# A change to a kernel

A Trainium2 kernel in raw Bass. Each change is traced through the code before it is run; then its result is given, and at the end why.

## The inputs

From the reference program:

~~~python
kernel_name = 'mk_adj_resnorm_d1_adj_r2_81a51c'
_drawn_inputs = setup_inputs
def setup_inputs(seed: int=0):
    np.random.seed(seed)
    _w = jnp.asarray
    def _rec_inputs():
        import jax
        import jax.numpy as jnp
        _gk = jax.random.key(seed)
        x = -0.006082 + 1.001 * jax.random.normal(jax.random.fold_in(_gk, 1), (4096, 64), jnp.float32)
        _w = (1.0 + jnp.arange(4096, dtype=jnp.float32)) ** (-0.5)
        _w = _w / _w.mean()
        _pij = jnp.clip(0.00195312 * _w[:, None] * _w[None, :], 0.0, 1.0)
        _a = jax.random.uniform(jax.random.fold_in(_gk, 2), (4096, 4096)) < _pij
        adj = _a.astype(jnp.int32)
        return (x, adj)
    x, adj = _rec_inputs()
    def _L0_gnn_setup():
        import jax, jax.numpy as jnp
        import numpy as np
        ALPHA = 0.2
        NEG_INF = -9000000000000000.0
        key = jax.random.key(seed)
        k1, k2, k3, k4 = jax.random.split(key, 4)
        N, F_IN, F_OUT = (512, 64, 64)
        h = jax.random.normal(k1, (N, F_IN), dtype=jnp.float32)
        adj = jax.random.randint(k2, (N, N), 0, 2, dtype=jnp.int32)
        lim_W = 1.414 * np.sqrt(6.0 / (F_IN + F_OUT))
        W = jax.random.uniform(k3, (F_IN, F_OUT), minval=-lim_W, maxval=lim_W, dtype=jnp.float32)
        lim_a = 1.414 * np.sqrt(6.0 / (2 * F_OUT + 1))
        a = jax.random.uniform(k4, (2 * F_OUT, 1), minval=-lim_a, maxval=lim_a, dtype=jnp.float32)
        return {'h': h, 'adj': adj, 'W': W, 'a': a}
    _L0_gnn_all = _L0_gnn_setup()
    _L0_gnn_in = {k: v for k, v in _L0_gnn_all.items() if k in ('W', 'a')}
    del _L0_gnn_all
    return {'x': x, 'adj': adj, 'L0_gnn_W': _L0_gnn_in['W'], 'L0_gnn_a': _L0_gnn_in['a']}
def setup_inputs(seed=0):
    import zlib
    import numpy as np
    out = dict(_drawn_inputs(seed))
    spreads = {}
    factors = {}
    for name, (base, spread) in spreads.items():
        noise = np.random.default_rng([zlib.crc32(name.encode()), seed]).standard_normal(out[name].shape)
        drawn = base * np.exp(spread * noise) if base else spread * noise
        out[name] = jnp.asarray(drawn.astype(out[name].dtype))
    for name, factor in factors.items():
        out[name] = (out[name] * factor).astype(out[name].dtype)
    return out
~~~

## The kernel

This version passes the check below. Lines that stand in the diff are not repeated here, as marked.

~~~python
import concourse.bass as bass
from concourse import mybir
from contextlib import ExitStack
F32 = mybir.dt.float32
BF16 = mybir.dt.bfloat16
I32 = mybir.dt.int32
ALU = mybir.AluOpType
ACT = mybir.ActivationFunctionType
AX_X = mybir.AxisListType.X
# ... lines 10 to 59 stand in the diff
        def sem(name):
# ... lines 61 to 71 stand in the diff
        ident = sb("ident", [P, P])
        g_edge = sb("g_edge", [P, 1])
        g_top = sb("g_top", [1, 1])
        g_max = sb("g_max", [P, 1])
        bias_q = sb("bias_q", [P, 1])
        bias_f = sb("bias_f", [P, 1])
        gt = sb("gt", [P, JT, SQUARE])
# ... lines 79 to 105 stand in the diff
        xn_landed = sem("xn_landed")
        adj_landed = [sem(f"adj_landed{s}") for s in range(RING)]
        consts_ready = sem("consts_ready")
        ident_ready = sem("ident_ready")
        wa_ready = sem("wa_ready")
        wa2_ready = sem("wa2_ready")
        wa1_ready = sem("wa1_ready")
        g_ready = sem("g_ready")
        gt_ready = sem("gt_ready")
        wh_ready = sem("wh_ready")
        wh_turned = sem("wh_turned")
        edge_ready = sem("edge_ready")
        edge_turned = sem("edge_turned")
        top_ready = sem("top_ready")
        top_spread = sem("top_spread")
        g_max_ready = sem("g_max_ready")
        biases_ready = sem("biases_ready")
        q_ready = sem("q_ready")
        v_den_ready = sem("v_den_ready")
        v_ready = sem("v_ready")
        v_high_ready = sem("v_high_ready")
        f_ready = sem("f_ready")
        r_exp = sem("r_exp")
        r_ready = sem("r_ready")
# ... lines 130 to 200 stand in the diff
                act.wait_ge(adj_landed[slot], 16 * landed)
# ... lines 202 to 222 stand in the diff
            act.wait_ge(biases_ready, 2)
            act.wait_ge(gt_ready, 2)
# ... lines 225 to 316 stand in the diff
                dve.tensor_scalar(r[:, cols], r[:, cols], 1.0, None, ALU.min).then_inc(r_ready, 1)
            def turn_wh(half, part):
                dve.wait_ge(wh_ready, 2 * half + part + 1)
                dve.transpose(v[:, half * JH:(half + 1) * JH, part * SQUARE:(part + 1) * SQUARE],
# ... lines 321 to 330 stand in the diff
            for half in range(2):
                dve.transpose(gt[:, half * JH:(half + 1) * JH, :],
                              ps[:, SPARE[half], :].rearrange("p (t s) -> p t s", s=SQUARE)).then_inc(gt_ready, 1)
                if half == 0:
                    dve.wait_ge(edge_turned, 1)
                    dve.reduce_max(g_top[:, :], ps[0:1, SMALL, 0:P], AX_X).then_inc(top_ready, 1)
            dve.wait_ge(top_spread, 1)
            dve.tensor_copy(g_max[:, :], ps[:, SMALL, P:P + 1]).then_inc(g_max_ready, 1)
            dve.wait_ge(g_max_ready, 1)
            dve.tensor_scalar(bias_q[:, :], g_max[:, :], -(1 - SLOPE), None, ALU.mult).then_inc(biases_ready, 1)
            dve.tensor_scalar(bias_f[:, :], g_max[:, :], -SLOPE, None, ALU.mult).then_inc(biases_ready, 1)
            turn_wh(0, 0)
            turn_wh(0, 1)
            dve.wait_ge(v_den_ready, 1)
# ... lines 345 to 416 stand in the diff
            pe.wait_ge(wa1_ready, 1)
            pe.wait_ge(edge_ready, 1)
            pe.matmul(ps[0:1, SMALL, 0:P], g_edge[:, :], ident[:, :], start=True, stop=True)\
              .then_inc(edge_turned, 1)
            make_f(0)
            pe.wait_ge(top_ready, 1)
            pe.matmul(ps[:, SMALL, P:P + 1], ones[0:1, :], g_top[:, :], start=True, stop=True)\
              .then_inc(top_spread, 1)
            make_f(1)
            make_f(2)
            pe.wait_ge(g_max_ready, 1)
# ... lines 428 to 499 stand in the diff
~~~

## The check

Each version is built for the chip and then run in the instruction-level simulator with its race detector on. The run must end, and the outputs must be finite and agree with the reference within bounds. A version can fail by a data race, a semaphore race, a deadlock, NaN or inf, wrong values, a read of memory that it has not written, or a refusal by the build. The simulator fills memory that was never written with NaN and refuses most reads of bytes that still belong to an earlier tile. The race detector takes semaphore waits and drains, with what follows from them, as order. Queue order serves between TensorE's matmuls and transposes, except in the row-tile case below; on another engine it does not order a compute instruction's write after an earlier compute instruction's read, whatever the distance. It also counts as data races, when nothing orders them, two engines on one PSUM bank and 32-partition quadrant, reads included; two matmuls from different row tiles of one tiling mode into one bank and quadrant; and two Pool instructions in which different Q7 cores both read or both write the same 16 partitions, the cores being counted from each operand's start partition. A wait on an engine's compute instruction covers its earlier compute instructions. Most reads of SBUF or PSUM bytes last written under another tensor's name are refused, padding included.

## Change 1, to the kernel above

~~~diff
--- before.py
+++ after.py
@@ -10,50 +10,39 @@
 P = 128
 SLOPE = 0.2
 EPS = 1e-5
-WIDTHS = (2048, 1536, 512)
+BLOCKS = 2
 SQUARE = 32
 QUARTERS = P // SQUARE
 BANK = 512
-WIDEST = max(WIDTHS)
+BLOCK = QUARTERS * BANK
+TILES = BLOCK // P
+PARTS = 2
+PT = TILES // PARTS
 RING = 8
 MASKS = 4
 PROBS = 4
-DVE_STEPS = 15
-POOL_STEPS = 6
 SETS = ((0, 1, 2), (3, 4, 5))
 SPARE = (6, 7)
-TURN_AT = (None, 2, 0)
-ATTEND_AT = (None, 4, 1)
-RESIDUAL_AT = (None, 7, 3)
-SQUARES_AT = (None, 10, 5)
-EXP_AT = (None, 8, 3)
-STORE_AT = (None, 15, 7)
-def load_plan(n_nodes):
-    plan, base, first = [], 0, 0
-    for width in WIDTHS:
-        per = WIDEST // width
-        loads = n_nodes // P // per
-        plan.append((base, width, per, first, loads))
-        base, first = base + width, first + loads
-    assert base == n_nodes
-    return plan
-def gat_layer(nc, xt, xn, w, wt, a, adj, out):
-    D = w.shape[0]
+TURN_AT = (2, 3)
+X_EXP_AT = (6, 8)
+SQUARES_AT = (10, 12)
+EXP_AT = (8, 9)
+SQ_AT = (11, 13)
+STORE_AT = (14, 15)
+def gat_layer(nc, xt, xn, weights_in, adj, out):
+    D = 64
     N = 2 * xt.shape[1]
-    LOADS = adj.shape[0]
-    PLAN = load_plan(N)
-    BLOCKS = len(PLAN)
-    JT = N // P
+    LOADS = adj.shape[1]
+    JT = LOADS
     JH = JT // 2
     V = D + SQUARE
     FC = N // BANK
-    F_FIRST = PLAN[0][1] // BANK
-    TILES = WIDEST // P
     F_BANKS = (0, 1, 2, 3) + SPARE * 2
     WH_BANKS = ((4, 5), SPARE)
+    CONSTS = 5
     SMALL = 3
-    assert 2 * D == P and 2 * SQUARE == D and N // 2 == QUARTERS * BANK and FC == len(F_BANKS)
-    assert F_FIRST == 4 and LOADS % RING == 0 and RING % MASKS == 0 and RING % PROBS == 0
+    assert 2 * D == P and 2 * SQUARE == D and N == BLOCKS * BLOCK and FC == len(F_BANKS)
+    assert LOADS % RING == 0 and RING % MASKS == 0 and RING % PROBS == 0 and LOADS >= 2 * RING
     with ExitStack() as ctx:
         def sb(name, shape, dt=F32):
             return ctx.enter_context(nc.sbuf_tensor(name, shape, dt))
@@ -61,11 +50,13 @@
             return ctx.enter_context(nc.semaphore(name))
         xt_s = sb("xt_s", [P, N // 2])
         xn_s = sb("xn_s", [P, N // P * D])
-        wt_s = sb("wt_s", [D, P])
-        a_s = sb("a_s", [D, 2])
-        w_s = sb("w_s", [P, D])
-        wa1 = sb("wa1", [P, P])
-        wa2 = sb("wa2", [P, SQUARE])
+        weights_s = sb("weights_s", [P, 2 * D + P + 2])
+        w_s = (weights_s[:, 0:D], weights_s[:, D:2 * D])
+        wt_s = weights_s[0:D, 2 * D:2 * D + P]
+        a_s = weights_s[0:D, 2 * D + P:2 * D + P + 2]
+        half_ones = sb("half_ones", [P, 2, P])
+        wa1 = sb("wa1", [P, 2, P])
+        wa2 = sb("wa2", [P, 2, SQUARE])
         x_sum = sb("x_sum", [P, 1])
         x_sums = sb("x_sums", [P, P])
         ones = sb("ones", [P, P])
@@ -79,27 +70,28 @@
         q = sb("q", [P, JT])
         v = sb("v", [P, JT, V])
         r = sb("r", [P, N])
-        sum_wh = sb("sum_wh", [P, D])
-        ring = sb("ring", [P, RING, WIDEST], I32)
-        mask = sb("mask", [P, MASKS, WIDEST], BF16)
-        probs = sb("probs", [P, PROBS, WIDEST])
-        h_s = sb("h_s", [P, TILES * D])
-        den_s = sb("den_s", [P, TILES * SQUARE])
-        iso = sb("iso", [P, TILES])
-        den = sb("den", [P, TILES])
-        rden = sb("rden", [P, TILES])
-        iso_n = sb("iso_n", [P, TILES])
-        iso_sq_s = sb("iso_sq_s", [P, TILES * D])
-        neg_cent_s = sb("neg_cent_s", [P, TILES * D])
-        exp_s = sb("exp_s", [P, TILES * D])
-        res_s = sb("res_s", [P, TILES * D])
-        row_sum = sb("row_sum", [P, TILES])
-        mean = sb("mean", [P, TILES])
-        sq_sum = sb("sq_sum", [P, TILES])
-        var = sb("var", [P, TILES])
-        minus_half = sb("minus_half", [P, TILES])
-        rstd = sb("rstd", [P, TILES])
-        y_s = sb("y_s", [P, TILES * D])
+        mean_wh = sb("mean_wh", [P, D])
+        exp_wh = sb("exp_wh", [P, D])
+        edgeless_elu = sb("edgeless_elu", [P, D])
+        ring = sb("ring", [P, RING, BLOCK], I32)
+        mask = sb("mask", [P, MASKS, BLOCK], BF16)
+        probs = sb("probs", [P, PROBS, BLOCK])
+        h_s = sb("h_s", [P, PARTS, PT, D])
+        den_s = sb("den_s", [P, PARTS, PT, SQUARE])
+        iso = sb("iso", [P, PARTS, PT])
+        den = sb("den", [P, PARTS, PT])
+        rden = sb("rden", [P, PARTS, PT])
+        xe_s = sb("xe_s", [P, PARTS, PT, D])
+        exp_s = sb("exp_s", [P, PARTS, PT, D])
+        res_s = sb("res_s", [P, PARTS, PT, D])
+        row_sum = sb("row_sum", [P, PARTS, PT])
+        mean = sb("mean", [P, PARTS, PT])
+        cent_s = sb("cent_s", [P, PARTS, PT, D])
+        sq_s = sb("sq_s", [P, PARTS, PT, D])
+        sq_sum = sb("sq_sum", [P, PARTS, PT])
+        var = sb("var", [P, PARTS, PT])
+        minus_half = sb("minus_half", [P, PT])
+        rstd = sb("rstd", [P, PARTS, PT])
         ps = ctx.enter_context(nc.psum_tensor("ps", [P, 8, BANK], F32))
         w_landed = sem("w_landed")
         xt_landed = sem("xt_landed")
@@ -130,71 +122,84 @@
         x_sum_ready = sem("x_sum_ready")
         x_sums_ready = sem("x_sums_ready")
         sum_wh_summed = sem("sum_wh_summed")
-        sum_wh_ready = sem("sum_wh_ready")
+        mean_wh_ready = sem("mean_wh_ready")
+        exp_wh_ready = sem("exp_wh_ready")
+        edgeless_steps = sem("edgeless_steps")
+        xn_lowered = sem("xn_lowered")
         mask_ready = sem("mask_ready")
         probs_ready = sem("probs_ready")
         probs_used = sem("probs_used")
-        elu_ready = sem("elu_ready")
-        dve_epi = sem("dve_epi")
-        pool_epi = sem("pool_epi")
-        y_stored = sem("y_stored")
-        (TURN_DEN, TURN_LOW, TURN_HIGH, ISO, NUM_ISO, RDEN, H, H_ALL, H_NEG, X_EXP, RES, ROW_SUM, MEAN,
-         SQ_SUM, VAR) = range(1, DVE_STEPS + 1)
-        ISO_N, H_ISO, CENT, SQ, RSTD, Y = range(1, POOL_STEPS + 1)
-        def flat(buf, b):
-            return buf[:, 0:PLAN[b][1] // P * D]
-        def tiled(buf, b):
-            return flat(buf, b).rearrange("p (t d) -> p t d", d=D)
-        def of(per_tile, b):
-            return per_tile[:, 0:PLAN[b][1] // P]
-        def over_cols(per_tile, b):
-            tiles = PLAN[b][1] // P
-            return per_tile[:, 0:tiles].unsqueeze(2).to_broadcast([P, tiles, D])
-        def x_cols(b):
-            base, width = PLAN[b][:2]
-            return slice(base // P * D, (base + width) // P * D)
+        dve_epi = [sem(f"dve_epi{p}") for p in range(PARTS)]
+        pool_epi = [sem(f"pool_epi{p}") for p in range(PARTS)]
+        h_exp_ready = [sem(f"h_exp_ready{p}") for p in range(PARTS)]
+        sq_ready = [sem(f"sq_ready{p}") for p in range(PARTS)]
+        y_ready = [sem(f"y_ready{p}") for p in range(PARTS)]
+        y_stored = [sem(f"y_stored{p}") for p in range(PARTS)]
+        TURN_DEN, ISO, DEN, RDEN, TURN_LOW, TURN_HIGH, H, X_EXP, RES, ROW_SUM, MEAN, CENT, SQ_SUM, VAR = range(1, 15)
+        DVE_STEPS = VAR
+        ISO_ELU, XE, RSTD = range(1, 4)
+        POOL_STEPS = RSTD
+        def flat(buf, p):
+            return buf[:, p, :, :].rearrange("p t d -> p (t d)")
+        def over_cols(per_tile):
+            return per_tile.unsqueeze(2).to_broadcast([P, PT, D])
+        def x_cols(b, p):
+            at = (b * TILES + p * PT) * D
+            return slice(at, at + PT * D)
+        adj_all = adj.rearrange("b n p i -> (b n) p i")
         block = ctx.enter_context(nc.Block())
         @block.sync
         def _(sp):
+            sp.dma_start(weights_s[:, :], weights_in).then_inc(w_landed, 16)
             sp.dma_start(xt_s[:, :], xt).then_inc(xt_landed, 16)
             for k in range(RING):
-                sp.dma_start(ring[:, k, :], adj[k]).then_inc(adj_landed[k], 16)
+                sp.dma_start(ring[:, k, :], adj[0, k]).then_inc(adj_landed[k], 16)
             sp.dma_start(xn_s[:, :], xn).then_inc(xn_landed, 16)
-            with sp.Fori(1, LOADS // RING) as turn:
+            with sp.Fori(1, BLOCKS * LOADS // RING) as turn:
                 for k in range(RING):
                     sp.wait_ge(mask_ready, (turn - 1) * RING + k + 1)
-                    sp.dma_start(ring[:, k, :], adj[turn * RING + k]).then_inc(adj_landed[k], 16)
+                    sp.dma_start(ring[:, k, :], adj_all[turn * RING + k]).then_inc(adj_landed[k], 16)
         @block.gpsimd
         def _(pool):
+            pool.memset(half_ones[:, :, :], 0.0).then_inc(consts_ready, 1)
             pool.memset(ones[:, :], 1.0).then_inc(consts_ready, 1)
             pool.memset(minus_half[:, :], -0.5).then_inc(consts_ready, 1)
-            pool.wait_ge(consts_ready, 2)
+            pool.wait_ge(consts_ready, 3)
+            pool.memset(half_ones[0:D, 0, :], 1.0).then_inc(consts_ready, 1)
+            pool.wait_ge(consts_ready, 4)
+            pool.memset(half_ones[D:P, 1, :], 1.0).then_inc(consts_ready, 1)
+            pool.wait_ge(consts_ready, CONSTS)
             pool.affine_select(out=ident[:, :], in_=ones[:, :], compare_op=ALU.is_equal, fill=0.0, base=0,
                                pattern=[[-1, P]], channel_multiplier=1).then_inc(ident_ready, 1)
             pool.wait_ge(v_den_ready, 2)
             pool.wait_ge(wh_turned, 4)
             pool.tensor_tensor(v[:, JH:JT, 0:D], v[:, JH:JT, 0:D], v[:, JH:JT, D:D + 1].to_broadcast([P, JH, D]),
                                ALU.mult).then_inc(v_high_ready, 1)
-            pool.wait_ge(sum_wh_ready, 1)
+            def extend_x(b, p):
+                if b:
+                    pool.wait_ge(dve_epi[p], (b - 1) * DVE_STEPS + X_EXP)
+                pool.wait_ge(dve_epi[p], b * DVE_STEPS + ISO)
+                pool.tensor_tensor(xe_s[:, p, :, :], edgeless_elu[:, :].unsqueeze(1).to_broadcast([P, PT, D]),
+                                   over_cols(iso[:, p, :]), ALU.mult).then_inc(pool_epi[p], 1)
+                pool.wait_ge(pool_epi[p], b * POOL_STEPS + ISO_ELU)
+                pool.tensor_tensor(flat(xe_s, p), flat(xe_s, p), xn_s[:, x_cols(b, p)], ALU.add)\
+                    .then_inc(pool_epi[p], 1)
+            def invert_deviation(b, p):
+                pool.wait_ge(dve_epi[p], b * DVE_STEPS + VAR)
+                pool.tensor_tensor(rstd[:, p, :], var[:, p, :], minus_half[:, :], ALU.pow).then_inc(pool_epi[p], 1)
+            def scale_rows(b, p):
+                pool.wait_ge(pool_epi[p], b * POOL_STEPS + RSTD)
+                pool.tensor_tensor(cent_s[:, p, :, :], cent_s[:, p, :, :], over_cols(rstd[:, p, :]), ALU.mult)\
+                    .then_inc(y_ready[p], 1)
+            pool.wait_ge(edgeless_steps, 2)
+            pool.wait_ge(xn_lowered, 1)
             for b in range(BLOCKS):
-                dve_past, pool_past = b * DVE_STEPS, b * POOL_STEPS
-                iso_h, cent, sq = tiled(iso_sq_s, b), tiled(neg_cent_s, b), tiled(iso_sq_s, b)
-                pool.wait_ge(dve_epi, dve_past + RDEN)
-                pool.tensor_tensor(of(iso_n, b), of(iso, b), of(rden, b), ALU.mult).then_inc(pool_epi, 1)
-                pool.wait_ge(pool_epi, pool_past + ISO_N)
-                pool.tensor_tensor(iso_h, sum_wh[:, :].unsqueeze(1).to_broadcast(list(iso_h.shape)),
-                                   over_cols(iso_n, b), ALU.mult).then_inc(pool_epi, 1)
-                pool.wait_ge(dve_epi, dve_past + MEAN)
-                pool.tensor_tensor(cent, tiled(res_s, b), over_cols(mean, b), ALU.subtract)\
-                    .then_inc(pool_epi, 1)
-                pool.wait_ge(pool_epi, pool_past + CENT)
-                pool.tensor_tensor(sq, cent, cent, ALU.mult).then_inc(pool_epi, 1)
-                pool.wait_ge(dve_epi, dve_past + VAR)
-                pool.tensor_tensor(of(rstd, b), of(var, b), of(minus_half, b), ALU.pow).then_inc(pool_epi, 1)
-                pool.wait_ge(pool_epi, pool_past + RSTD)
-                if b:
-                    pool.wait_ge(y_stored, 16 * b)
-                pool.tensor_tensor(tiled(y_s, b), cent, over_cols(rstd, b), ALU.mult).then_inc(pool_epi, 1)
+                for p in range(PARTS):
+                    extend_x(b, p)
+                for p in range(PARTS):
+                    invert_deviation(b, p)
+                    if b < BLOCKS - 1:
+                        scale_rows(b, p)
         @block.scalar
         def _(act):
             def make_mask(n, slot, landed, slot_used):
@@ -202,21 +207,19 @@
                 if slot_used:
                     act.wait_ge(probs_ready, n - MASKS + 1)
                 act.activation(mask[:, slot % MASKS, :], ring[:, slot, :], ACT.Relu).then_inc(mask_ready, 1)
-            def elu_exp(b):
-                act.wait_ge(dve_epi, b * DVE_STEPS + H_NEG)
-                act.activation(flat(exp_s, b), flat(neg_cent_s, b), ACT.Exp).then_inc(elu_ready, 1)
-            def store(b):
-                act.wait_ge(pool_epi, b * POOL_STEPS + Y)
-                act.dma_start(out[:, x_cols(b)], flat(y_s, b)).then_inc(y_stored, 16)
+            def exp_h(b, p):
+                act.wait_ge(dve_epi[p], b * DVE_STEPS + H)
+                act.activation(flat(exp_s, p), flat(h_s, p), ACT.Exp).then_inc(h_exp_ready[p], 1)
+            def square(b, p):
+                act.wait_ge(dve_epi[p], b * DVE_STEPS + CENT)
+                act.activation(flat(sq_s, p), flat(cent_s, p), ACT.Square).then_inc(sq_ready[p], 1)
+            def store(b, p):
+                act.wait_ge(y_ready[p], b + 1)
+                act.dma_start(out[:, x_cols(b, p)], flat(cent_s, p)).then_inc(y_stored[p], 16)
             def r_chunk(c):
                 act.wait_ge(f_ready, c + 1)
                 act.activation(r[:, c * BANK:(c + 1) * BANK], ps[:, F_BANKS[c], :], ACT.Exp,
                                bias=bias_q[:, :], scale=-(1 - SLOPE)).then_inc(r_exp, 1)
-            act.dma_start(wt_s[:, 0:D], wt).then_inc(w_landed, 16)
-            act.dma_start(wt_s[:, D:P], wt).then_inc(w_landed, 16)
-            act.dma_start(a_s[:, :], a).then_inc(w_landed, 16)
-            act.dma_start(w_s[0:D, :], w).then_inc(w_landed, 16)
-            act.dma_start(w_s[D:P, :], w).then_inc(w_landed, 16)
             act.wait_ge(xt_landed, 16)
             act.activation(mask[:, MASKS - 1, 0:N // 2], xt_s[:, :], ACT.Copy, accum_out=x_sum[:, :])\
                .then_inc(x_sum_ready, 1)
@@ -225,92 +228,104 @@
             act.activation(q[:, :], gt[:, :, 0], ACT.Exp, bias=bias_q[:, :], scale=1 - SLOPE).then_inc(q_ready, 1)
             act.activation(v[:, 0:JH, D:V], gt[:, 0:JH, :], ACT.Exp, bias=bias_f[:, :], scale=SLOPE)\
                .then_inc(v_den_ready, 1)
-            for c in range(F_FIRST):
+            for c in range(FC // 2):
                 r_chunk(c)
             act.wait_ge(x_sum_ready, 1)
-            for b, (_, _, _, first, loads) in enumerate(PLAN):
-                straight = min(loads, RING if b == 0 else 2 * RING)
-                for k in range(straight):
-                    n = first + k
-                    make_mask(n, n % RING, n // RING + 1, n >= MASKS)
-                    if b == 0 and k == 0:
-                        act.activation(v[:, JH:JT, D:V], gt[:, JH:JT, :], ACT.Exp, bias=bias_f[:, :],
-                                       scale=SLOPE).then_inc(v_den_ready, 1)
-                    if b == 0 and F_FIRST <= k < FC:
-                        r_chunk(k)
-                    if b and k == EXP_AT[b]:
-                        elu_exp(b - 1)
-                    if b and k == STORE_AT[b]:
-                        store(b - 1)
-                if straight < loads:
-                    with act.Fori(straight // RING, loads // RING) as turn:
-                        for k in range(RING):
-                            make_mask(turn * RING + first + k, k, turn + first // RING + 1, True)
-            elu_exp(BLOCKS - 1)
-            store(BLOCKS - 1)
-            act.wait_ge(y_stored, 16 * BLOCKS)
+            for k in range(RING):
+                make_mask(k, k, 1, k >= MASKS)
+                if k == 0:
+                    act.activation(v[:, JH:JT, D:V], gt[:, JH:JT, :], ACT.Exp, bias=bias_f[:, :],
+                                   scale=SLOPE).then_inc(v_den_ready, 1)
+                if FC // 2 <= k < FC:
+                    r_chunk(k)
+            with act.Fori(1, LOADS // RING) as turn:
+                for k in range(RING):
+                    make_mask(turn * RING + k, k, turn + 1, True)
+            act.wait_ge(mean_wh_ready, 2)
+            act.activation(exp_wh[:, :], exp_wh[:, :], ACT.Exp).then_inc(exp_wh_ready, 1)
+            for k in range(2 * RING):
+                n = LOADS + k
+                make_mask(n, n % RING, n // RING + 1, True)
+                for p in range(PARTS):
+                    if k == EXP_AT[p]:
+                        exp_h(0, p)
+                    if k == SQ_AT[p]:
+                        square(0, p)
+                    if k == STORE_AT[p]:
+                        store(0, p)
+            with act.Fori((LOADS + 2 * RING) // RING, 2 * LOADS // RING) as turn:
+                for k in range(RING):
+                    make_mask(turn * RING + k, k, turn + 1, True)
+            for p in range(PARTS):
+                exp_h(1, p)
+            for p in range(PARTS):
+                square(1, p)
+            for p in range(PARTS):
+                store(1, p)
+            for p in range(PARTS):
+                act.wait_ge(y_stored[p], 16 * BLOCKS)
         @block.vector
         def _(dve):
             def weights(b, n, slot, jt, slot_used):
-                base, width, per = PLAN[b][:3]
                 dve.wait_ge(mask_ready, n + 1)
                 if slot_used:
                     dve.wait_ge(probs_used, n - PROBS + 1)
-                for t in range(per):
-                    cols = slice(t * width, (t + 1) * width)
-                    op = dve.scalar_tensor_tensor(out=probs[:, slot % PROBS, cols], in0=r[:, base:base + width],
-                                                  scalar=q[:, bass.ds(jt + t, 1)],
-                                                  in1=mask[:, slot % MASKS, cols], op0=ALU.max, op1=ALU.min)
-                op.then_inc(probs_ready, 1)
-            def turn_sums(b):
-                _, width, _, first, loads = PLAN[b]
-                dve.wait_ge(probs_used, first + loads)
-                low, high, weight = SETS[b % 2]
-                chunk = width // QUARTERS
-                def squares(bank):
-                    return ps[:, bank, 0:chunk].rearrange("p (t s) -> p t s", s=SQUARE)
-                dve.transpose(den_s[:, 0:chunk].rearrange("p (t s) -> p t s", s=SQUARE), squares(weight))\
-                   .then_inc(dve_epi, 1)
-                dve.transpose(tiled(h_s, b)[:, :, 0:SQUARE], squares(low)).then_inc(dve_epi, 1)
-                dve.transpose(tiled(h_s, b)[:, :, SQUARE:D], squares(high)).then_inc(dve_epi, 1)
-            def invert_sums(b):
+                dve.scalar_tensor_tensor(out=probs[:, slot % PROBS, :], in0=r[:, b * BLOCK:(b + 1) * BLOCK],
+                                         scalar=q[:, bass.ds(jt, 1)], in1=mask[:, slot % MASKS, :],
+                                         op0=ALU.max, op1=ALU.min).then_inc(probs_ready, 1)
+            def squares(b, p, sums):
+                return ps[:, SETS[b][sums], p * PT * SQUARE:(p + 1) * PT * SQUARE]\
+                    .rearrange("p (t s) -> p t s", s=SQUARE)
+            def turn_weight_sums(b, p):
                 past = b * DVE_STEPS
-                weight = den_s[:, 0:PLAN[b][1] // QUARTERS].rearrange("p (t s) -> p t s", s=SQUARE)[:, :, 0]
-                dve.wait_ge(dve_epi, past + TURN_DEN)
-                dve.tensor_scalar(of(iso, b), weight, 0.0, None, ALU.is_equal).then_inc(dve_epi, 1)
-                dve.wait_ge(dve_epi, past + ISO)
-                dve.scalar_tensor_tensor(out=of(den, b), in0=of(iso, b), scalar=float(N), in1=weight,
-                                         op0=ALU.mult, op1=ALU.add).then_inc(dve_epi, 1)
-                dve.wait_ge(dve_epi, past + NUM_ISO)
-                dve.reciprocal(of(rden, b), of(den, b)).then_inc(dve_epi, 1)
-            def attend(b):
+                dve.wait_ge(probs_used, (b + 1) * LOADS)
+                dve.transpose(den_s[:, p, :, :], squares(b, p, 2)).then_inc(dve_epi[p], 1)
+                dve.wait_ge(dve_epi[p], past + TURN_DEN)
+                dve.tensor_scalar(iso[:, p, :], den_s[:, p, :, 0], 0.0, None, ALU.is_equal)\
+                   .then_inc(dve_epi[p], 1)
+                dve.wait_ge(dve_epi[p], past + ISO)
+                dve.tensor_tensor(den[:, p, :], iso[:, p, :], den_s[:, p, :, 0], ALU.add).then_inc(dve_epi[p], 1)
+                dve.wait_ge(dve_epi[p], past + DEN)
+                dve.reciprocal(rden[:, p, :], den[:, p, :]).then_inc(dve_epi[p], 1)
+            def attend(b, p):
                 past = b * DVE_STEPS
-                dve.wait_ge(dve_epi, past + RDEN)
-                dve.tensor_tensor(tiled(h_s, b), tiled(h_s, b), over_cols(rden, b), ALU.mult)\
-                   .then_inc(dve_epi, 1)
-                dve.wait_ge(pool_epi, b * POOL_STEPS + H_ISO)
-                dve.wait_ge(dve_epi, past + H)
-                dve.tensor_tensor(flat(h_s, b), flat(h_s, b), flat(iso_sq_s, b), ALU.add).then_inc(dve_epi, 1)
-                dve.wait_ge(dve_epi, past + H_ALL)
-                dve.tensor_scalar(flat(neg_cent_s, b), flat(h_s, b), 0.0, None, ALU.min).then_inc(dve_epi, 1)
-            def add_residual(b):
+                dve.transpose(h_s[:, p, :, 0:SQUARE], squares(b, p, 0)).then_inc(dve_epi[p], 1)
+                dve.transpose(h_s[:, p, :, SQUARE:D], squares(b, p, 1)).then_inc(dve_epi[p], 1)
+                dve.wait_ge(dve_epi[p], past + TURN_HIGH)
+                dve.tensor_tensor(h_s[:, p, :, :], h_s[:, p, :, :], over_cols(rden[:, p, :]), ALU.mult)\
+                   .then_inc(dve_epi[p], 1)
+            def add_exp(b, p):
+                dve.wait_ge(h_exp_ready[p], b + 1)
+                dve.wait_ge(pool_epi[p], b * POOL_STEPS + XE)
+                dve.scalar_tensor_tensor(out=flat(exp_s, p), in0=flat(exp_s, p), scalar=1.0, in1=flat(xe_s, p),
+                                         op0=ALU.min, op1=ALU.add).then_inc(dve_epi[p], 1)
+            def add_h(b, p):
+                dve.wait_ge(dve_epi[p], b * DVE_STEPS + X_EXP)
+                dve.scalar_tensor_tensor(out=flat(res_s, p), in0=flat(h_s, p), scalar=0.0, in1=flat(exp_s, p),
+                                         op0=ALU.max, op1=ALU.add).then_inc(dve_epi[p], 1)
+            def sum_rows(b, p):
+                dve.wait_ge(dve_epi[p], b * DVE_STEPS + RES)
+                dve.reduce_sum(row_sum[:, p, :], res_s[:, p, :, :], AX_X).then_inc(dve_epi[p], 1)
+            def centre(b, p):
                 past = b * DVE_STEPS
-                dve.wait_ge(elu_ready, b + 1)
-                dve.scalar_tensor_tensor(out=flat(exp_s, b), in0=flat(exp_s, b), scalar=-1.0,
-                                         in1=xn_s[:, x_cols(b)], op0=ALU.add, op1=ALU.add).then_inc(dve_epi, 1)
-                dve.wait_ge(dve_epi, past + X_EXP)
-                dve.scalar_tensor_tensor(out=flat(res_s, b), in0=flat(h_s, b), scalar=0.0, in1=flat(exp_s, b),
-                                         op0=ALU.max, op1=ALU.add).then_inc(dve_epi, 1)
-                dve.wait_ge(dve_epi, past + RES)
-                dve.reduce_sum(of(row_sum, b), tiled(res_s, b), AX_X).then_inc(dve_epi, 1)
-                dve.wait_ge(dve_epi, past + ROW_SUM)
-                dve.tensor_scalar(of(mean, b), of(row_sum, b), 1.0 / D, None, ALU.mult).then_inc(dve_epi, 1)
-            def sum_squares(b):
-                past = b * DVE_STEPS
-                dve.wait_ge(pool_epi, b * POOL_STEPS + SQ)
-                dve.reduce_sum(of(sq_sum, b), tiled(iso_sq_s, b), AX_X).then_inc(dve_epi, 1)
-                dve.wait_ge(dve_epi, past + SQ_SUM)
-                dve.tensor_scalar(of(var, b), of(sq_sum, b), 1.0 / D, EPS, ALU.mult, ALU.add).then_inc(dve_epi, 1)
+                dve.wait_ge(dve_epi[p], past + ROW_SUM)
+                dve.tensor_scalar(mean[:, p, :], row_sum[:, p, :], 1.0 / D, None, ALU.mult)\
+                   .then_inc(dve_epi[p], 1)
+                dve.wait_ge(dve_epi[p], past + MEAN)
+                if b:
+                    dve.wait_ge(y_stored[p], 16 * b)
+                dve.tensor_tensor(cent_s[:, p, :, :], res_s[:, p, :, :], over_cols(mean[:, p, :]), ALU.subtract)\
+                   .then_inc(dve_epi[p], 1)
+            def sum_squares(b, p):
+                dve.wait_ge(sq_ready[p], b + 1)
+                dve.reduce_sum(sq_sum[:, p, :], sq_s[:, p, :, :], AX_X).then_inc(dve_epi[p], 1)
+                dve.wait_ge(dve_epi[p], b * DVE_STEPS + SQ_SUM)
+                dve.tensor_scalar(var[:, p, :], sq_sum[:, p, :], 1.0 / D, EPS, ALU.mult, ALU.add)\
+                   .then_inc(dve_epi[p], 1)
+            def scale_rows(b, p):
+                dve.wait_ge(pool_epi[p], b * POOL_STEPS + RSTD)
+                dve.tensor_tensor(cent_s[:, p, :, :], cent_s[:, p, :, :], over_cols(rstd[:, p, :]), ALU.mult)\
+                   .then_inc(y_ready[p], 1)
             def cap_r(c):
                 dve.wait_ge(r_exp, c + 1)
                 cols = slice(c * BANK, (c + 1) * BANK)
@@ -321,10 +336,11 @@
                               ps[:, WH_BANKS[half][part], :].rearrange("p (t s) -> p t s", s=SQUARE))\
                    .then_inc(wh_turned, 1)
             dve.wait_ge(wa_ready, 1)
-            dve.wait_ge(consts_ready, 2)
-            dve.tensor_scalar(wa2[:, :], ones[:, 0:SQUARE], ps[:, SMALL, 1:2], None, ALU.mult)\
+            dve.wait_ge(consts_ready, CONSTS)
+            dve.tensor_scalar(wa2[:, :, :], half_ones[:, :, 0:SQUARE], ps[:, SMALL, 1:2], None, ALU.mult)\
                .then_inc(wa2_ready, 1)
-            dve.tensor_scalar(wa1[:, :], ones[:, :], ps[:, SMALL, 0:1], None, ALU.mult).then_inc(wa1_ready, 1)
+            dve.tensor_scalar(wa1[:, :, :], half_ones[:, :, :], ps[:, SMALL, 0:1], None, ALU.mult)\
+               .then_inc(wa1_ready, 1)
             dve.wait_ge(g_ready, 1)
             dve.reduce_max(g_edge[:, :], ps[:, SPARE[0]:SPARE[1] + 1, :].rearrange("p u n -> p (u n)"), AX_X)\
                .then_inc(edge_ready, 1)
@@ -345,72 +361,83 @@
             dve.wait_ge(wh_turned, 2)
             dve.tensor_tensor(v[:, 0:JH, 0:D], v[:, 0:JH, 0:D], v[:, 0:JH, D:D + 1].to_broadcast([P, JH, D]),
                               ALU.mult).then_inc(v_ready, 1)
-            for c in range(F_FIRST):
+            for c in range(FC // 2):
                 cap_r(c)
             dve.wait_ge(q_ready, 1)
-            dve.wait_ge(r_ready, F_FIRST)
-            for b, (_, _, per, first, loads) in enumerate(PLAN):
-                straight = min(loads, RING if b == 0 else 2 * RING)
-                if b == 1:
-                    dve.wait_ge(r_ready, FC)
-                    dve.wait_ge(xn_landed, 16)
-                for k in range(straight):
-                    n = first + k
-                    weights(b, n, n % RING, per * k, n >= PROBS)
-                    if b == 0 and k == 0:
-                        turn_wh(1, 0)
-                        turn_wh(1, 1)
-                    if b == 0 and F_FIRST <= k < FC:
-                        cap_r(k)
-                    if b == 0 and k == 1:
-                        dve.wait_ge(x_sum_ready, 1)
-                        dve.tensor_scalar(x_sums[:, :], ones[:, :], x_sum[:, 0:1], None, ALU.mult)\
-                           .then_inc(x_sums_ready, 1)
-                    if b and k == TURN_AT[b]:
-                        turn_sums(b - 1)
-                        invert_sums(b - 1)
-                    if b and k == ATTEND_AT[b]:
-                        attend(b - 1)
-                    if b and k == RESIDUAL_AT[b]:
-                        add_residual(b - 1)
-                    if b and k == SQUARES_AT[b]:
-                        sum_squares(b - 1)
-                if straight < loads:
-                    with dve.Fori(straight // RING, loads // RING) as turn:
-                        for k in range(RING):
-                            weights(b, turn * RING + first + k, k, (turn * RING + k) * per, True)
-                if b == 0:
-                    dve.wait_ge(sum_wh_summed, 1)
-                    dve.tensor_copy(sum_wh[:, :], ps[:, SPARE[0], 0:D]).then_inc(sum_wh_ready, 1)
-            turn_sums(BLOCKS - 1)
-            invert_sums(BLOCKS - 1)
-            attend(BLOCKS - 1)
-            add_residual(BLOCKS - 1)
-            sum_squares(BLOCKS - 1)
+            dve.wait_ge(r_ready, FC // 2)
+            for k in range(RING):
+                weights(0, k, k, k, k >= PROBS)
+                if k == 0:
+                    turn_wh(1, 0)
+                    turn_wh(1, 1)
+                if k == 1:
+                    dve.wait_ge(x_sum_ready, 1)
+                    dve.tensor_scalar(x_sums[:, :], ones[:, :], x_sum[:, 0:1], None, ALU.mult)\
+                       .then_inc(x_sums_ready, 1)
+                if FC // 2 <= k < FC:
+                    cap_r(k)
+            with dve.Fori(1, LOADS // RING) as turn:
+                for k in range(RING):
+                    weights(0, turn * RING + k, k, turn * RING + k, True)
+            dve.wait_ge(sum_wh_summed, 1)
+            dve.tensor_scalar(mean_wh[:, :], ps[:, SPARE[0], 0:D], 1.0 / N, None, ALU.mult)\
+               .then_inc(mean_wh_ready, 1)
+            dve.tensor_scalar(exp_wh[:, :], ps[:, SPARE[0], 0:D], 1.0 / N, 0.0, ALU.mult, ALU.min)\
+               .then_inc(mean_wh_ready, 1)
+            dve.wait_ge(r_ready, FC)
+            dve.wait_ge(xn_landed, 16)
+            dve.tensor_scalar(xn_s[:, :], xn_s[:, :], -1.0, None, ALU.add).then_inc(xn_lowered, 1)
+            for k in range(2 * RING):
+                n = LOADS + k
+                weights(1, n, n % RING, k, True)
+                if k == 1:
+                    dve.wait_ge(exp_wh_ready, 1)
+                    dve.tensor_scalar(exp_wh[:, :], exp_wh[:, :], -1.0, None, ALU.add)\
+                       .then_inc(edgeless_steps, 1)
+                    dve.wait_ge(edgeless_steps, 1)
+                    dve.wait_ge(mean_wh_ready, 2)
+                    dve.scalar_tensor_tensor(out=edgeless_elu[:, :], in0=mean_wh[:, :], scalar=0.0,
+                                             in1=exp_wh[:, :], op0=ALU.max, op1=ALU.add)\
+                       .then_inc(edgeless_steps, 1)
+                for p in range(PARTS):
+                    if k == TURN_AT[p]:
+                        turn_weight_sums(0, p)
+                        attend(0, p)
+                    if k == X_EXP_AT[p]:
+                        add_exp(0, p)
+                        add_h(0, p)
+                        sum_rows(0, p)
+                        centre(0, p)
+                    if k == SQUARES_AT[p]:
+                        sum_squares(0, p)
+            with dve.Fori(2, LOADS // RING) as turn:
+                for k in range(RING):
+                    weights(1, turn * RING + k + LOADS, k, turn * RING + k, True)
+            for step in (turn_weight_sums, attend, add_exp, add_h, sum_rows, centre, sum_squares, scale_rows):
+                for p in range(PARTS):
+                    step(1, p)
         @block.tensor
         def _(pe):
-            def halves(half):
-                return slice(half * D, (half + 1) * D)
             def quarter(c):
                 return slice(c * SQUARE, (c + 1) * SQUARE)
-            pe.wait_ge(w_landed, 16 * 5)
-            pe.matmul(ps[:, SMALL, 0:2], wt_s[:, :], a_s[:, :], start=True, stop=True).then_inc(wa_ready, 1)
+            pe.wait_ge(w_landed, 16)
+            pe.matmul(ps[:, SMALL, 0:2], wt_s, a_s, start=True, stop=True).then_inc(wa_ready, 1)
             pe.wait_ge(xt_landed, 16)
             pe.wait_ge(wa2_ready, 1)
-            for c in range(QUARTERS):
-                for half in range(2):
-                    mm = pe.matmul(ps[quarter(c), SPARE[half], :], wa2[halves(half), :],
-                                   xt_s[halves(half), c * BANK:(c + 1) * BANK], start=True, stop=True)
+            for half in range(2):
+                for c in range(QUARTERS):
+                    mm = pe.matmul(ps[quarter(c), SPARE[half], :], wa2[:, half, :],
+                                   xt_s[:, c * BANK:(c + 1) * BANK], start=True, stop=True)
             mm.then_inc(g_ready, 1)
             def make_wh(half):
                 for part in range(2):
                     for c in range(QUARTERS):
-                        mm = pe.matmul(ps[quarter(c), WH_BANKS[half][part], :], w_s[halves(half), quarter(part)],
-                                       xt_s[halves(half), c * BANK:(c + 1) * BANK], start=True, stop=True)
+                        mm = pe.matmul(ps[quarter(c), WH_BANKS[half][part], :], w_s[half][:, quarter(part)],
+                                       xt_s[:, c * BANK:(c + 1) * BANK], start=True, stop=True)
                     mm.then_inc(wh_ready, 1)
             def make_f(c):
                 half, at = c // (FC // 2), c % (FC // 2) * BANK
-                pe.matmul(ps[:, F_BANKS[c], :], wa1[halves(half), :], xt_s[halves(half), at:at + BANK],
+                pe.matmul(ps[:, F_BANKS[c], :], wa1[:, half, :], xt_s[:, at:at + BANK],
                           start=True, stop=True).then_inc(f_ready, 1)
             make_wh(0)
             pe.wait_ge(ident_ready, 1)
@@ -428,72 +455,57 @@
             make_f(3)
             pe.wait_ge(gt_ready, 2)
             make_wh(1)
-            def add_load(b, k):
-                _, width, per, first, _ = PLAN[b]
-                n, chunk = first + k, width // QUARTERS
+            def add_load(b, jt):
+                n = b * LOADS + jt
                 pe.wait_ge(probs_ready, n + 1)
-                for t in range(per):
-                    jt = per * k + t
-                    for part in range(V // SQUARE):
-                        for c in range(QUARTERS):
-                            at = t * width + c * chunk
-                            mm = pe.matmul(ps[quarter(c), SETS[b % 2][part], 0:chunk], v[:, jt, quarter(part)],
-                                           probs[:, n % PROBS, at:at + chunk],
-                                           start=(jt == 0), stop=(jt == JT - 1))
+                for part in range(V // SQUARE):
+                    for c in range(QUARTERS):
+                        mm = pe.matmul(ps[quarter(c), SETS[b][part], :], v[:, jt, quarter(part)],
+                                       probs[:, n % PROBS, c * BANK:(c + 1) * BANK],
+                                       start=(jt == 0), stop=(jt == JT - 1))
                 mm.then_inc(probs_used, 1)
             pe.wait_ge(v_ready, 1)
-            for b, (_, _, _, _, loads) in enumerate(PLAN):
-                if b >= 2:
-                    pe.wait_ge(dve_epi, (b - 2) * DVE_STEPS + TURN_HIGH)
-                for k in range(loads):
-                    if b == 0 and k == JH:
-                        pe.wait_ge(v_high_ready, 1)
-                    add_load(b, k)
-                    if b == 0 and F_FIRST <= k + 2 < FC:
-                        if k + 2 < F_FIRST + 2:
-                            pe.wait_ge(wh_turned, 4)
-                        else:
-                            pe.wait_ge(r_exp, k + 1)
-                        make_f(k + 2)
-                    if b == 0 and k == FC:
-                        pe.wait_ge(x_sums_ready, 1)
-                        pe.wait_ge(r_exp, FC)
-                        pe.matmul(ps[:, SPARE[0], 0:D], x_sums[:, :], w_s[:, :], start=True, stop=True)\
-                          .then_inc(sum_wh_summed, 1)
+            for jt in range(JT):
+                if jt == JH:
+                    pe.wait_ge(v_high_ready, 1)
+                add_load(0, jt)
+                c = jt + 2
+                if FC // 2 <= c < FC:
+                    if c < FC // 2 + len(SPARE):
+                        pe.wait_ge(wh_turned, 4)
+                    else:
+                        pe.wait_ge(r_exp, c - len(SPARE) + 1)
+                    make_f(c)
+                if jt == FC:
+                    pe.wait_ge(x_sums_ready, 1)
+                    pe.wait_ge(r_exp, FC)
+                    pe.matmul(ps[:, SPARE[0], 0:D], x_sums[:, :], w_s[0], start=True, stop=False)
+                    pe.matmul(ps[:, SPARE[0], 0:D], x_sums[:, :], w_s[1], start=False, stop=True)\
+                      .then_inc(sum_wh_summed, 1)
+            for jt in range(JT):
+                add_load(1, jt)
 def kernel(x, adj, L0_gnn_W, L0_gnn_a):
     import numpy as np
     import concourse.bacc as bacc
     from concourse.bass_utils import run_bass_kernel_spmd
     x, adj, W, a = (np.asarray(t) for t in (x, adj, L0_gnn_W, L0_gnn_a))
     N, D = x.shape
-    plan = load_plan(N)
-    order = np.concatenate([
-        base + np.arange(width).reshape(QUARTERS, SQUARE, width // P).transpose(0, 2, 1).ravel()
-        for base, width, *_ in plan
-    ])
-    j_order = order.reshape(2, QUARTERS, N // P // 2, SQUARE).transpose(0, 2, 1, 3).reshape(N // P, P)
-    adj_t = np.ascontiguousarray(adj.T)
-    loads = []
-    for base, width, per, _, n_loads in plan:
-        rows = adj_t[j_order.ravel()][:, order[base:base + width]].reshape(n_loads, per, P, width)
-        rows = rows.transpose(0, 2, 1, 3).reshape(n_loads, P, per * width)
-        pad = WIDEST - per * width
-        loads.append(np.pad(rows, ((0, 0), (0, 0), (0, pad))) if pad else rows)
+    order = np.arange(N).reshape(BLOCKS, QUARTERS, SQUARE, TILES).transpose(0, 1, 3, 2)
+    j_order = order.transpose(0, 2, 1, 3).ravel()
+    order = order.ravel()
+    adj_rows = np.ascontiguousarray(adj.T)[j_order][:, order]
     arrays = {
         "xt": np.ascontiguousarray(x[order].T.reshape(D, 2, N // 2).transpose(1, 0, 2)).reshape(2 * D, N // 2),
-        "xn": np.ascontiguousarray(np.concatenate(
-            [x[base:base + width].reshape(P, width // P * D) for base, width, *_ in plan], axis=1)),
-        "w": np.ascontiguousarray(W),
-        "wt": np.ascontiguousarray(W.T),
-        "a": np.ascontiguousarray(a.reshape(2, D).T),
-        "adj": np.ascontiguousarray(np.concatenate(loads)),
+        "xn": np.ascontiguousarray(x.reshape(BLOCKS, P, TILES * D).transpose(1, 0, 2)).reshape(P, N // P * D),
+        "weights": np.concatenate([np.pad(W, ((0, D), (0, 0))), np.pad(W, ((D, 0), (0, 0))),
+                                   np.tile(W.T, (2, 2)), np.tile(a.reshape(2, D).T, (2, 1))], axis=1),
+        "adj": np.ascontiguousarray(adj_rows.reshape(N // P, P, BLOCKS, BLOCK).transpose(2, 0, 1, 3)),
     }
     nc = bacc.Bacc("TRN2", target_bir_lowering=False, num_devices=1)
     ins = {name: nc.dram_tensor(f"in_{name}", t.shape, mybir.dt.from_np(t.dtype), kind="ExternalInput").ap()
            for name, t in arrays.items()}
     out = nc.dram_tensor("out", (P, N // P * D), F32, kind="ExternalOutput").ap()
-    gat_layer(nc, ins["xt"], ins["xn"], ins["w"], ins["wt"], ins["a"], ins["adj"], out)
+    gat_layer(nc, ins["xt"], ins["xn"], ins["weights"], ins["adj"], out)
     got = run_bass_kernel_spmd(nc, [{f"in_{name}": t for name, t in arrays.items()}], core_ids=[0])
     y = got.results[0]["out"]
-    return np.concatenate([y[:, base // P * D:(base + width) // P * D].reshape(width, D)
-                           for base, width, *_ in plan])
+    return y.reshape(P, BLOCKS, TILES, D).transpose(1, 0, 2, 3).reshape(N, D)
~~~

### Trace

1. The diff, hunk by hunk.
   - Constants: `BLOCKS=2`, `BLOCK=2048`, `TILES=16`, `PARTS=2`, `PT=8`; `CONSTS=5`.
   - Tensors: one `weights_s` [P,258] with views `w_s`, `wt_s`, `a_s`; `half_ones`, 3-D `wa1`/`wa2`; epilogue tensors split by part p.
   - Semaphores: `dve_epi`, `pool_epi`, `h_exp_ready`, `sq_ready`, `y_ready` and `y_stored` per part; `exp_wh_ready`, `edgeless_steps`, `xn_lowered`.
   - SP: loads the weights and a 64-load adjacency. Pool: memsets, `extend_x`, `invert_deviation`, `scale_rows`. ACT: `exp_h`, `square`, `store`. DVE: new epilogue and edgeless path.
   - PE: zero-padded K=128 matmuls, two-step mean sum, blocks on banks 0-2 and 3-5. Host: new order and packing.

2. Space. The big items are ring 65536, mask 16384, probs 32768, r 16384, v 12288, xt and xn 16384, and about 27 KiB of epilogue tensors. All tensors come to about 196800 bytes against about 208 KiB usable (SBUF page of the Trainium skill). That leaves over 15 KiB.

3. Weights. Columns 0:64 are W over zeros and 64:128 zeros over W. Columns 128:256 are W.T tiled, and 256:258 are a. So `wt_s` on partitions 0-63 is [W.T|W.T], and `ps[:, SMALL, 0:2]` holds W·a on both halves. The product with `half_ones[:, half, :]` zeroes the other half's rows, so K=128 over `xt_s` picks one half. `w_landed` reaches 16 from one DMA, and PE is the only reader.

4. Pool memsets. Does the memset starting at partition 64 meet the full memset, counted on other Q7 cores? The first three give `consts_ready` 3. `pool.wait_ge(consts_ready, 3)` precedes the first half and wait 4 the second. DVE waits 5. Such a completion wait orders the memsets; it is there.

5. Early PSUM. g goes to banks 6 and 7, wh to 4,5 then 6,7, f to 0-3 then 6,7,6,7. `make_f(4)` comes after `add_load(0,2)` with `wh_turned` 4; `make_f(6)` waits `r_exp` 5, `make_f(7)` waits 6. The sum at jt=8 waits `r_exp` 8, so bank 6 is free. Its first matmul has start=True, and the second adds with nothing between in that bank. Since `x_sums` carries both half sums, w_s[0] plus w_s[1] gives the full sum.

6. Ring and masks. LOADS=32. SP turns 1 to 7 wait `mask_ready` (turn-1)*8+k+1. Loads 32 to 47 wait landed 5 and 6 times 16, and the last `Fori(6, 8)` waits 7 and 8. The final n is 63. Slots n%4 agree on ACT, DVE and PE. Mask reuse waits `probs_ready` n-3; probs reuse waits `probs_used` n-3.

7. Could the edgeless path hang? ACT finishes masks 0-31, then waits `mean_wh_ready` 2. DVE reaches those writes after weights(0,31) and `sum_wh_summed`, which PE gives after load 8. ACT's in-place Exp precedes mask 32. DVE waits `exp_wh_ready` at k=1, subtracts 1, waits `edgeless_steps` 1 and writes `edgeless_elu`. Pool waits 2 and `xn_lowered`. No cycle exists.

8. Step numbers on `dve_epi[p]`: den transpose 1, iso 2, den 3, rden 4, low 5, high 6, H 7, exp 8, res 9, row 10, mean 11, cent 12, sq_sum 13, var 14. The issue order matches the range. Pool counts 1, 2, 3 and then 4, 5, 6.

9. Interleave deadlock. DVE at k=6 waits `h_exp_ready[0]`. ACT gives it after mask 40, which needs `probs_ready` 37, reached by DVE at k=4. At k=8 part 1 needs mask 41, hence 38, given at k=5. Squares at k=10 need mask 43, hence 40, given at k=7; at k=12, mask 45, hence 42, given at k=9. Store 0 after mask 46 needs VAR from k=10, and store 1 after mask 47 needs VAR from k=12. DVE already has enough masks for both.

10. PSUM in the epilogue. DVE transposes banks 0-2 after `probs_used` 32 while PE writes 3-5; ACT reads no PSUM then. Block 1 starts in bank 3 after f chunk 3 was read, through `r_exp`, `r_ready` and probs. Matmuls of one bank use different column quadrants with all 128 rows, so start flags do not clear each other (PSUM page of the Trainium skill).

11. Block 1 reuse, where same-engine write after read counts.
    - `h_s`: add_h's read is covered by DVE's wait on RES, ACT's read by `h_exp_ready`.
    - `den_s`: the wait on DEN. `den` and `rden`: the waits on TURN_HIGH and X_EXP.
    - `iso`: Pool's read is covered by the XE wait. `xe_s`: Pool waits X_EXP.
    - `res_s`, `mean`: the SQ_SUM wait covers CENT. `sq_sum`: block 1's wait on 15 covers step 14.
    - `sq_s`: ACT waits CENT 26, later than SQ_SUM 13.
    - `cent_s`: DVE waits `y_stored[p]` 16.

12. Does Pool's `rstd` write in block 1 race its own read in `scale_rows(0, p)`? No direct wait on `y_ready` stands on Pool. The chain is: Pool's read increments `y_ready[p]`, ACT waits and stores, the DMA raises `y_stored[p]`, DVE waits it in `centre(1, p)`, and Pool waits VAR 28. The read is ordered before the write. The same chain covers Pool's read of `var`.

13. Mixed incrementers on `y_ready[p]`: Pool first, DVE second. DVE's comes after `y_stored[p]`, hence after ACT's wait for 1, so that wait cannot be met by it. ACT's second store follows DVE's wait for 16. The last waits are 32 on each part.

14. Values. With no edge, den=1 and h=0; the result is 0+1+(x-1)+elu(mean). Otherwise max(h,0)+min(exp h,1)+x-1. Both match residual plus ELU. Column (c,t,s) is node b*2048+(c*32+s)*16+t, which after the 32×32 transpose is partition c*32+s, tile t, as in xn and the output reshape. `j_order` (b,t,c,s) matches v's tiles.

15. Operands. Pool touches SBUF only and PSUM goes to DVE and ACT. `den_s[:, p, :, 0]` is a [P,8] strided view, and the broadcasts give [P,8,64]. The merge of `b n` for adj is contiguous.

16. The riskiest new access is Pool's block 1 write of `rstd`, closed by `dve.wait_ge(y_stored[p], 16 * b)` and the VAR wait. No fault was found; a pass is the forecast.

Verdict before the run: it passes the check (chance of passing: 90 in 100).

### Result

The version passed the check.

## Why change 1 passed

A near version failed with a data race:

~~~text
RaceCondition: Serialization hazard (Pool instruction with Q7 core 0 writing SBUF partitions 64-79 then Pool instruction with Q7 core 4 writing SBUF partitions 64-79): the earlier instruction is Pool instruction #8 and engine Pool is only synchronized with Pool instructions through #4 when the current instruction issues; two Q7 cores both reading, or both writing, the same 16 SBUF partitions at the same time can corrupt data and hang the Pool engine (seen on trn2 hardware). Make the Pool engine wait for the earlier instruction's completion before it issues the current one.
Earlier instruction:
[cut]
~~~

From that version to this one:

~~~diff
--- before.py
+++ after.py
@@ -40,5 +40,5 @@
     F_BANKS = (0, 1, 2, 3) + SPARE * 2
     WH_BANKS = ((4, 5), SPARE)
-    CONSTS = 6
+    CONSTS = 5
     SMALL = 3
     assert 2 * D == P and 2 * SQUARE == D and N == BLOCKS * BLOCK and FC == len(F_BANKS)
@@ -162,9 +162,11 @@
         @block.gpsimd
         def _(pool):
-            for rows, half, value in ((slice(0, D), 0, 1.0), (slice(D, P), 0, 0.0),
-                                      (slice(0, D), 1, 0.0), (slice(D, P), 1, 1.0)):
-                pool.memset(half_ones[rows, half, :], value).then_inc(consts_ready, 1)
+            pool.memset(half_ones[:, :, :], 0.0).then_inc(consts_ready, 1)
             pool.memset(ones[:, :], 1.0).then_inc(consts_ready, 1)
             pool.memset(minus_half[:, :], -0.5).then_inc(consts_ready, 1)
+            pool.wait_ge(consts_ready, 3)
+            pool.memset(half_ones[0:D, 0, :], 1.0).then_inc(consts_ready, 1)
+            pool.wait_ge(consts_ready, 4)
+            pool.memset(half_ones[D:P, 1, :], 1.0).then_inc(consts_ready, 1)
             pool.wait_ge(consts_ready, CONSTS)
             pool.affine_select(out=ident[:, :], in_=ones[:, :], compare_op=ALU.is_equal, fill=0.0, base=0,
~~~

The delicate place is Pool's start-up. `pool.memset(half_ones[D:P, 1, :], 1.0)` starts at partition 64, so Q7 core 0 writes partitions 64-79. In any full-height Pool write core 4 writes those partitions. The message states the rule: two cores writing the same 16 partitions need Pool to wait for the earlier completion, even when the tensors differ.

The three full memsets start at partition 0 and share one core map. `pool.wait_ge(consts_ready, 3)` completes them before any half-height memset. `pool.wait_ge(consts_ready, CONSTS)`, with five increments, completes the half memsets before the full-height `affine_select`.

The near version issued four half-height memsets, the last on `half_ones[D:P, 1, :]`, then `pool.memset(ones[:, :], 1.0)` with no wait between. The message gives core 0 then core 4 on partitions 64-79, with the earlier instruction #8 and Pool synchronized only through #4. The later instruction is cut, but the likely pair is that last half memset and the `ones` memset. Disjoint tensors did not help, because the rule goes by partition and core.

On a chip. No chip run of this version is shown, and a pass in the simulator leaves that open.

The trace in hindsight. The forecast was right. Step 4 decided it: it asked whether the memset at partition 64 meets a full memset on other Q7 cores, and closed this with the waits for 3 and 4. It left unsaid that Pool's own wait on `CONSTS` covers the later `affine_select`. The space total of 196800 bytes, the mask and probability thresholds in step 9 and the values 26 and 28 in steps 11 and 12 recount correctly. The pass settles, for the simulator, the doubts on the edgeless path, the `rstd` reuse and the shared `y_ready`. No step rested on left-out lines.

To carry over. When a Pool write is split into pieces that start at different partitions, count the Q7 cores from each operand's start and look for a Pool completion wait between it and neighbouring Pool writes to the same partitions, even when they go to other tensors.
